# A change to a kernel

A Trainium2 kernel in raw Bass. Each change is traced through the code before it is run; then its result is given, and at the end why.

## The inputs

From the reference program:

~~~python
kernel_name = 'mk_gnn_ffn_d2_gnn_r8_9377a1'
~~~

The reference program's inputs, by name, type and shape:

~~~text
x: float32 [6250, 256]
src: int32 [100000]
dst: int32 [100000]
edge_weight: float32 [100000]
L0_gnn_w_nbr: float32 [256, 256]
L0_gnn_w_own: float32 [256, 256]
L0_gnn_bias: float32 [256]
L0_ffn_Wr: float32 [256, 8]
L0_ffn_br: float32 [8]
L0_ffn_ln_g: float32 [8, 256]
L0_ffn_ln_b: float32 [8, 256]
L0_ffn_W1: float32 [8, 256, 1024]
L0_ffn_b1: float32 [8, 1024]
L0_ffn_W2: float32 [8, 1024, 256]
L0_ffn_b2: float32 [8, 256]
L1_gnn_W: float32 [3, 256, 256]
L1_gnn_b: float32 [3, 256]
L1_gnn_gamma: float32 [3, 256]
L1_gnn_beta: float32 [3, 256]
L1_ffn_W_fx: float32 [256, 512]
L1_ffn_b_fx: float32 [512]
L1_ffn_W_x: float32 [256, 512]
L1_ffn_b_x: float32 [512]
L1_ffn_W_slice: float32 [64, 64]
L1_ffn_b_slice: float32 [64]
L1_ffn_W_q: float32 [64, 64]
L1_ffn_W_k: float32 [64, 64]
L1_ffn_W_v: float32 [64, 64]
L1_ffn_W_out: float32 [512, 256]
L1_ffn_b_out: float32 [256]
L1_ffn_temperature: float32 [1, 8, 1, 1]
~~~

## The kernel

This version passes the check below. Parts that the changes do not touch are left out, as marked.

~~~python
from contextlib import ExitStack
import concourse.bass as bass
from concourse import mybir
P = 128
F32 = mybir.dt.float32
BF16 = mybir.dt.bfloat16
F32R = mybir.dt.float32r
U8 = mybir.dt.uint8
I32 = mybir.dt.int32
U32 = mybir.dt.uint32
ALU = mybir.AluOpType
ACT = mybir.ActivationFunctionType
AX = mybir.AxisListType
EPS = 1e-5
N = 6250
D = 256
KD = D // P
NT = -(-N // P)
LAST = N - (NT - 1) * P
TG = 7
NG = NT // TG
# ... lines 22 to 33 left out
R = 32
OH = 4
AHEAD = OH - 1
Q = 4
# ... lines 38 to 40 left out
NE = 8
# ... lines 42 to 44 left out
COLS = (2 * N + NE * (P - 1)) // P
SINGLES = NE + (COLS - NE) % 2
WHOLE = (COLS - SINGLES) // 2
NBLK = WHOLE + SINGLES
SLOTS = COLS * P
FIVE = WHOLE // SINGLES
LAYERS = 3
# ... lines 52 to 58 left out
PAIRS = HEADS // 2
# ... lines 60 to 69 left out
CHAINS = 2
PC = 7
PT = NT // PC
AB, CV = 4, 3
# ... lines 74 to 85 stand in the diff
        self.AHEAD, self.LEAD = ahead, lead
        self.TD = 16 * f - 8
# ... lines 88 to 93 left out
        for t in range(0, f, 2):
            n = min(2, f - t)
            at = self.bucket_done(t + n - 1) + late
# ... lines 97 to 112 left out
        return next(k for k, (a, n, _) in enumerate(self.GROUPS) if a <= t < a + n)
# ... lines 114 to 118 left out
    return sum(1 for i in range(min(tiles, k // Q * Q + Q)) if i % ring // Q == x)
WIDE, NARROW = Pass(27, 752, 7, 10, AHEAD_MM, 0), Pass(23, 728, 10, 14, AHEAD_MM, 0)
PASSES = {1: Pass(27, 752, 7, 10, 0, 5), 2: WIDE, 3: NARROW}
F, TD, FN, TM = WIDE.F, WIDE.TD, NARROW.F, NARROW.TD
# ... lines 123 to 134 left out
PARTS = [(c, a, z) for c in ORDER for a, z in ((0, 3), (3, 5), (5, 7))]
# ... lines 136 to 139 left out
    return (sum(p.GT for p in done), sum(p.GG for p in done), sum(p.PIECES for p in done), sum(p.F for p in done))
def build(nc, ins, out, dram):
    with ExitStack() as top:
        def sb(name, shape, dt=F32, ctx=top):
            return ctx.enter_context(nc.sbuf_tensor(name, shape, dt))
        def pb(name, ctx, shape=(P, 512), dt=F32):
            return ctx.enter_context(nc.psum_tensor(name, list(shape), dt))
        def sem(name):
            return top.enter_context(nc.semaphore(name))
# ... lines 149 to 152 left out
        with ExitStack() as g:
            c.update(
# ... lines 155 to 158 left out
                dinv=sb("dinv", [P, NT], F32, g), apart=sb("apart", [P, 1], I32, g),
                mask=sb("mask", [P, 2, EG], F32, g), step_low=sb("step_low", [P, GM], F32, g), target=sb("target", [P, GGM], F32, g),
                mv=sb("mv", [P, NT, 2], F32, g), rs=sb("rs", [P, NT], F32, g),
            )
            c["ring"] = gather_ring(dram["table"], sem)
            c.update(s_clear=sem("a_clear"), s_x2=sem("a_x2"), s_hd=sem("a_hd"),
                     s_moved=[sem(f"a_moved{k}") for k in range(NG)])
# ... lines 166 to 187 left out
        stat = sb("stat_a", [P, TG, 6], F32, ctx)
        sd = sb("sd_a", [P, NT], F32, ctx)
# ... lines 190 to 212 left out
        firsts = sb("firsts", [P, P], F32, ctx)
# ... lines 214 to 220 left out
        s_const, s_clear, s_tiles, s_flat, s_acc = sem("n_const"), sem("n_clear"), sem("n_tiles"), sem("n_flat"), sem("n_acc")
# ... lines 222 to 224 left out
        s_mv, s_sd, s_rs, s_xn, s_xp, s_tab = sem("n_mv"), sem("n_sd"), sem("n_rs"), sem("n_xn"), sem("n_xp"), sem("n_tab")
# ... lines 226 to 236 left out
            return eng.tensor_scalar(xn[:, t % (4 * TG), :], c["X"][:, t, :], c["mv"][:, t, 0:1], c["rs"][:, t:t + 1],
                                     ALU.subtract, ALU.mult)
# ... lines 239 to 292 left out
            def root(g):
                act.wait_ge(s_mv, g * TG + TG)
                act.activation(sd[:, g * TG:(g + 1) * TG], c["mv"][:, g * TG:(g + 1) * TG, 1], ACT.Sqrt,
                               bias=c["eps"][:, 0:1]).then_inc(s_sd, 1)
            table = dram["table"].rearrange("(t p) d -> p t d", p=P)
            def store(g):
                act.wait_ge(s_xn, (g + 1) * ASIDE)
                act.wait_ge(s_xp, (g + 1) * (TG - ASIDE))
                o = g % 4 * TG
                act.dma_start(table[:, g * TG:(g + 1) * TG, :], xn[:, o:o + TG, :]).then_inc(s_x[g], 16)
# ... lines 303 to 445 left out
    pos_i, number, cnt, tot, off, before, now, stage, pW, pC, dst_i, ones = (t[k] for k in (
        "pos_i", "number", "cnt", "tot", "off", "before", "now", "stage", "pW", "pC", "dst_i", "ones"))
# ... lines 448 to 714 left out
        table=table, s_now=sem("s_now"), s_row=[sem(f"s_row{u}") for u in range(R // Q)],
        s_scaled=sem("s_scaled"), s_hot=sem("s_hot"), s_mm=sem("s_mm"), s_add=sem("s_add"),
    )
def steps_pool(nc, c, r, g, layer, table=None):
    table = r["table"] if table is None else table
# ... lines 720 to 730 left out
    scaled = isinstance(layer, int) and layer == 0
# ... lines 732 to 914 left out
    v.tensor_tensor(c["X"][:, t, :], c["X"][:, t, :], b["bias"][:, :], ALU.add).then_inc(q["own"], 1)
# ... lines 916 to 928 left out
    v.tensor_tensor(c["ACC"][:, t, 0:D], bank[:, 0:D], c["X"][:, t, :], ALU.add).then_inc(q["sum"], 1)
# ... lines 930 to 1000 left out
    u1, ut, lg, stat, mv, sd, rs, t8, i8 = (b[k] for k in ("u1", "ut", "lg", "stat", "mv", "sd", "rs", "t8", "i8"))
# ... lines 1002 to 1083 left out
            def root(i, k):
                t, n, _ = batch(i)
                act.wait_ge(q["mv"], t * 2 + (k * n + n))
                act.activation(sd[:, 0:n], mv[:, 0:n, 1], ACT.Sqrt, bias=c["eps"][:, 0:1]).then_inc(q["sd"], 1)
# ... lines 1088 to 1132 left out
            def sums(i):
                t, n, _ = batch(i)
                for k in range(n):
                    v.wait_ge(q["gM"], t + k + 1)
                    layer_sums(v, c, q, pL[k % 2], t + k)
# ... lines 1138 to 1167 left out
                    v.tensor_scalar(c["X"][:, t + k, :] if half else u1[:, k, :], source(t, k, half), mv[:, k, 0:1],
                                    rs[:, k:k + 1], ALU.subtract, ALU.mult).then_inc(q["x" if half else "u"], 1)
# ... lines 1170 to 1241 left out
    u1, ut, wr, br, lg, stat, mv, sd, rs, t8, i8, dsd = (
        b[k] for k in ("u1", "ut", "wr", "br", "lg", "stat", "mv", "sd", "rs", "t8", "i8", "dsd"))
# ... lines 1244 to 1334 left out
        before = sb("before", [P, P], F32, ctx)
# ... lines 1336 to 1403 left out
            v.tensor_tensor(moe["wt"][:, 1, :], moe["wt"][:, 0, :], ratio[:, :], ALU.mult)
# ... lines 1405 to 1461 left out
    M = 2 * TG
# ... lines 1463 to 1530 left out
def edges(nc, g, dram, d, n):
    k, x = n // CHAINS, n % CHAINS
    col = x * (TD // CHAINS) + k
    if n == 0:
        g.wait_ge(d["s_ix"], PLACED)
    nc.gpsimd.indirect_dma_start(
        out=dram["A"][:, :], out_offset=bass.IndirectOffsetOnAxis(ap=d["place"][:, col:col + 1], axis=0),
        in_=d["one"][:, col:col + 1], in_offset=None).then_inc(d["s_acc"][x], 16)
# ... lines 1539 to 1545 left out
def halves_before(b, ring=None):
    return sum(block_of(i)[2] for i in range(b) if ring is None or (b - i) % ring == 0)
def experts(nc, ins, dram, c, moe, d, sb, pb, sem):
    W = 3
    with ExitStack() as ctx:
# ... lines 1551 to 1561 left out
        s_w = [sem(f"e_w{q}") for q in range(W)]
# ... lines 1563 to 1607 left out
        def _(act):
            for b in range(NBLK):
                w = block_of(b)[2] * P
                for j in range(HJ // 2):
                    act.wait_ge(s_mm1, b * (HJ // 2) + j + 1)
                    for n in range(2):
                        k = 2 * j + n
                        a = act.activation(h[:, k, 0:w], pH[j][:, n * BR:n * BR + w], ACT.Gelu,
                                           bias=prm[:, b % 2, 2 * KD + k:2 * KD + k + 1])
# ... lines 1617 to 1650 left out
        def _(g):
            def tokens(b):
# ... lines 1653 to 1659 left out
            def results(b):
                _, at, n = block_of(b)
                g.wait_ge(s_y, halves_before(b + 1))
# ... lines 1663 to 1666 left out
            for b in range(4):
                tokens(b)
                if b > 1:
                    results(b - 2)
# ... lines 1671 to 1678 stand in the diff
            for b in (NBLK, NBLK + 1):
                g.wait_ge(s_tok[b % 2], 16 * halves_before(b, 2))
                g.wait_ge(s_st[b % 2], 16 * halves_before(b, 2))
# ... lines 1682 to 1684 left out
def edge_cells(v, c, d):
    ints, parts, flag, s_eq = d["ints"], d["parts"], d["flag"], d["s_eq"]
# ... lines 1687 to 1738 left out
        v.tensor_tensor(d["parts"][:, 1:3, :], d["parts"][:, 1:3, :], found, ALU.add).then_inc(s_eq, 1)
CELLED, COUNTED = 8, 8 + 4 + 4 * (SEEN // SHIFTS)
def dense_places(v, d, n):
    parts, s_eq, bucket, cell = d["parts"], d["s_eq"], d["place"][:, :].bitcast(F32), d["parts"][:, 0, :]
# ... lines 1743 to 1763 left out
class Parts:
    def __init__(self, nc, c, at, behind):
        self.behind, self.acc, self.x = behind, c["ACC"], c["X"]
        self.first, self.third = (c["x_at"] - c["acc_at"]) // 4, (at - c["acc_at"]) // 4
# ... lines 1768 to 1774 left out
    def firsts(self, a, z):
        return bass.AP(self.all, self.first + a * D, [[self.size, P], [D, z - a], [1, D]])
# ... lines 1777 to 1781 left out
def convolutions(nc, ins, out, dram, c, moe, d, sb, pb, sem):
    with ExitStack() as ctx:
        at = -(-nc.sbuf_base // 32) * 32
        c["parts"] = Parts(nc, c, at, sb("second_g", [P, NT - LT, D], F32, ctx))
        b_at = [at + k * TG * D * 4 for k in range(4)]
        w = sb("w_g", [P, LAYERS, KD, D], F32, ctx)
        vec = sb("vec_g", [P, 3, LAYERS, D], F32, ctx)
        b = dict(
            at=b_at, w=w, vec=vec, stat=sb("stat_g", [P, TG, 6], F32, ctx),
            mv=sb("mv_g", [P, TG, 2], F32, ctx), sd=sb("sd_g", [P, TG], F32, ctx), rs=sb("rs_g", [P, TG], F32, ctx),
# ... lines 1792 to 1801 left out
        ends = [sum(o[:k]) for k in range(len(o) + 1)]
        wfx, bfx, wo, bo, sums = (flat[:, ends[k]:ends[k + 1]] for k in range(len(o)))
        e.update(wfx=wfx.rearrange("p (k n) -> p k n", k=KD), bfx=bfx, wo=wo.rearrange("p (a d) -> p a d", a=PAIRS), bo=bo,
                 sums=sums.rearrange("p (a d) -> p a d", a=PAIRS),
                 near=flat[:, ends[-1]:ends[-1] + NEAR * HEADS_W].rearrange("p (t n) -> p t n", n=HEADS_W))
        bank = [pb(f"bank_g{k}", ctx) for k in range(8)]
        b.update(pS=bank[0:OH], pT=bank[4:6], pM=bank[6:8])
        with ExitStack() as own:
# ... lines 1810 to 1816 stand in the diff
        with nc.If(apart > 0):
            with ExitStack() as own:
# ... lines 1819 to 1825 stand in the diff
                b.update(z=sb("z_h", [P, 2, D], F32, own), xin=sb("xin_h", [P, 2, D], F32, own),
                         xt=sb("xt_h", [P, 2, D], F32, own))
                d.update(rows=sb("rows_h", [P, RG, D], F32, own), hot=sb("hot_h", [P, 2 * GB, LOW], F32, own),
                         mid=c["step_off"][:, 256:256 + 2 * D].bitcast(F32).rearrange("p (k d) -> p k d", k=2), spread=place,
                         piece=[nc.alloc_sbuf_tensor_at(f"piece_h{k}", [P, PC, P], U8, offset=at) for k, at in enumerate(
                             [c["moe_at"] + k * PC * P for k in range(AB - 1)] + [c["src_at"]])],
                         own=nc.alloc_sbuf_tensor_at("own_h", [P, P], F32R, offset=c["place_at"] + 8 * P),
                         counts=sb("counts_h", [P, CV, PC, P], F32R, own), bank=bank)
                d.update(parts=c["parts"])
# ... lines 1835 to 1840 left out
                         red=c["mv"][:, :, :].rearrange("p t k -> p (t k)")[:, 0:6 * HEADS].rearrange("p (u k h) -> p u k h", u=2, k=3), sdx=sb("sdx_h", [P, 2], F32, own))
# ... lines 1842 to 1860 left out
def attend_loads(sp, ins, e):
# ... lines 1862 to 1864 left out
    sp.dma_start(e["bo"], ins["L1_ffn_b_out"].rearrange("(o d) -> o d", o=1).to_broadcast([P, D])).then_inc(e["s_in"], 16)
def heads(ap):
    return ap.rearrange("p (h g) -> p h g", h=HEADS)
def per_head(ap):
    return ap.rearrange("p (h o) -> p h o", o=1).to_broadcast([P, HEADS, GS])
def moments(v, b, q, n, src):
    for u in range(TG):
        v.bn_stats(b["stat"][:, u, :], src(u)).then_inc(q["stat"], 1)
    v.wait_ge(q["stat"], n * TG + TG)
# ... lines 1874 to 1882 stand in the diff
        t = g * TG + u
        pe.wait_ge(q["xin"], l * NT + t + 1)
        if u >= 1:
            pe.wait_ge(q["xt"], l * NT + t)
        for k in range(KD):
            mm = pe.transpose(b["pT"][0][:, k * P:(k + 1) * P], b["xin"][:, u, k * P:(k + 1) * P], c["ident"][:, :])
# ... lines 1889 to 1903 left out
def nodes_scalar(act, c, b, q, l):
    with act.Fori(0, NG) as g:
# ... lines 1906 to 1911 left out
        for u in range(TG + 1):
# ... lines 1913 to 1915 left out
            if u > 0:
                t = g * TG + u - 1
                act.wait_ge(q["M"], l * NT + t + 2)
                settle(act)
                act.activation(c["ACC"][:, t, 0:D], b["pM"][(u - 1) % 2][:, 0:D], ACT.Copy,
                               scale=c["dinv"][:, bass.ds(t, 1)]).then_inc(q["h"], 1)
def nodes_sync(sp, dram, c, q, l):
    table = dram["table"].rearrange("(t p) d -> p t d", p=P)
# ... lines 1924 to 1980 stand in the diff
                pe.wait_ge(q["xin"], t + 1)
                if t >= 2:
                    pe.wait_ge(q["xt"], t - 1)
# ... lines 1984 to 1992 stand in the diff
                pe.wait_ge(q["xt"], t + 1)
                if t >= 2:
                    pe.wait_ge(q["h"], t - 1)
                for k in range(KD):
# ... lines 1997 to 2018 stand in the diff
            root(0)
# ... lines 2020 to 2074 stand in the diff
             bx=sb("bx_f", [P, PAIRS], F32, ctx), bxb=sb("bxb_f", [P, PAIRS, P], F32, ctx), bs=sb("bs_f", [P, GS], F32, ctx),
             tp=sb("tp_f", [P, HEADS], F32, ctx), rt=sb("rt_f", [P, HEADS], F32, ctx), pT=bank[0:2], pW=bank[2:4], pB=bank[0])
# ... lines 2077 to 2079 left out
def fold_sync(sp, ins, e, f):
    diag, s_in = e["diag"], f["s_in"]
    sp.wait_ge(f["s_zero"], 1)
    sp.dma_start(f["wx"][:, :, :], ins["L1_ffn_W_x"].rearrange("(k p) n -> p k n", p=P)).then_inc(s_in, 16)
    for n, name in enumerate(("L1_ffn_W_slice", "L1_ffn_W_q", "L1_ffn_W_k", "L1_ffn_W_v")):
        for a in range(2):
            sp.dma_start(diag[a * DH:(a + 1) * DH, n, a * DH:(a + 1) * DH], ins[name]).then_inc(s_in, 16)
    sp.dma_start(f["bx"][:, :], ins["L1_ffn_b_x"].rearrange("(a p) -> p a", p=P), allow_slow_non_contiguous=True).then_inc(s_in, 16)
    sp.dma_start(f["bs"][:, :], ins["L1_ffn_b_slice"].rearrange("(o g) -> o g", o=1).to_broadcast([P, GS])).then_inc(s_in, 16)
    sp.dma_start(f["tp"][:, :], ins["L1_ffn_temperature"].rearrange("o h a b -> o (h a b)").to_broadcast([P, HEADS])).then_inc(s_in, 16)
# ... lines 2090 to 2095 left out
def fold_products(pe, e, f):
    diag = e["diag"]
    pe.wait_ge(f["s_xt"], KD)
    for k in range(KD):
        for a in range(PAIRS):
            mm = pe.matmul(f["pW"][k][:, a * P:(a + 1) * P], f["wxt"][:, k, a, :], diag[:, 0, :], start=True, stop=True)
        mm.then_inc(f["s_mm"], 1)
    pe.wait_ge(f["s_v"], 1)
    for a in range(PAIRS):
        mm = pe.matmul(f["pB"][:, a * P:(a + 1) * P], f["bxb"][:, a, :], diag[:, 0, :], start=True, stop=True)
    mm.then_inc(f["s_mm"], 1)
def fold_biases(v, f):
    v.wait_ge(f["s_in"], 16 * FOLD_IN)
    for a in range(PAIRS):
        i = v.tensor_copy(f["bxb"][:, a, :], f["bx"][:, a:a + 1].to_broadcast([P, P]))
    i.then_inc(f["s_v"], 1)
    v.tensor_scalar(f["tp"][:, :], f["tp"][:, :], 0.1, 5.0, ALU.max, ALU.min).then_inc(f["s_v"], 1)
    for k in range(KD):
        v.wait_ge(f["s_T"], k + 1)
        v.tensor_copy(f["wxt"][:, k, :, :].rearrange("p a n -> p (a n)"), f["pT"][k][:, :]).then_inc(f["s_xt"], 1)
    v.wait_ge(f["s_v"], 2)
    v.reciprocal(f["rt"][:, :], f["tp"][:, :]).then_inc(f["s_v"], 1)
def fold_scales(v, e, f):
    wc, bc, rt = e["wc"], e["bc"], f["rt"]
    v.wait_ge(f["s_v"], 3)
    v.wait_ge(f["s_mm"], KD + 1)
    for h in range(HEADS):
        cols = slice(h * GS, (h + 1) * GS)
        for k in range(KD):
            v.tensor_scalar(wc[:, k, cols], f["pW"][k][:, cols], rt[:, h:h + 1], None, ALU.mult)
        i = v.tensor_tensor(bc[:, cols], f["pB"][:, cols], f["bs"][:, :], ALU.add)
    i.then_inc(f["s_v"], 1)
    v.wait_ge(f["s_v"], 4)
    for h in range(HEADS):
        cols = slice(h * GS, (h + 1) * GS)
        v.tensor_scalar(bc[:, cols], bc[:, cols], rt[:, h:h + 1], None, ALU.mult)
# ... lines 2132 to 2135 left out
def result_stats(v, c, b, q, t, n):
    v.wait_ge(q["zz"], t * 3 + n)
    settle(v)
    for k in range(n):
        v.bn_stats(b["stat"][:, k, :], c["ACC"][:, t + k, 0:D]).then_inc(q["zz"], 1)
def result_aggregates(v, b, q, t, n):
    v.wait_ge(q["zz"], t * 3 + 2 * n)
    settle(v)
    for k in range(n):
        v.bn_aggr(b["mv"][:, k, :], b["stat"][:, k, :]).then_inc(q["zz"], 1)
def result_kept(v, c, b, q, t, n):
# ... lines 2147 to 2153 stand in the diff
        @block.sync
        def _(sp):
# ... lines 2156 to 2170 stand in the diff
            steps_tensor(nc, c, r, pe, b["pS"], D, LAYERS)
        @block.scalar
        def _(act):
            with act.Fori(1, LAYERS) as l:
                nodes_scalar(act, c, b, q, l)
            with act.Fori(0, NG) as g:
                act.wait_ge(q["mv"], LAYERS * NT + g * TG + TG)
                act.activation(b["sd"][:, :], mv[:, :, 1], ACT.Sqrt, bias=c["eps"][:, 0:1]).then_inc(q["sd"], 1)
        @block.vector
        def _(v):
            def row(k, l):
                return vec[:, k, bass.ds(l, 1), :].rearrange("p o d -> p (o d)")
            def epilogue(l, g):
                n = l * NG + g
                for u in range(TG):
                    t = g * TG + u
                    v.scalar_tensor_tensor(out=z[:, u, :], in0=c["ACC"][:, t, 0:D], scalar=c["dinv"][:, bass.ds(t, 1)],
# ... lines 2188 to 2190 left out
                for u in range(TG):
                    v.scalar_tensor_tensor(out=z[:, u, :], in0=z[:, u, :], scalar=mv[:, u, 0:1], in1=row(1, l),
                                           op0=ALU.subtract, op1=ALU.mult).then_inc(q["z2"], 1)
                for u in range(TG):
# ... lines 2195 to 2200 stand in the diff
                settle(v)
                with v.Fori(0, NG) as g:
                    v.wait_ge(q["xin"], l * NT + g * TG)
# ... lines 2204 to 2210 stand in the diff
                for u in range(TG):
                    t = g * TG + u
                    v.scalar_tensor_tensor(out=c["ACC"][:, t, 0:D], in0=z[:, u, :], scalar=0.0, in1=c["X"][:, t, :],
                                           op0=ALU.max, op1=ALU.add).then_inc(q["zz"], 1)
                result_moments(v, c, b, q, g * TG, TG)
def layers_hybrid(nc, ins, dram, c, b, d, e, q):
    z, vec, xin, xt, stat, mv, sd, rs = (b[k] for k in ("z", "vec", "xin", "xt", "stat", "mv", "sd", "rs"))
    bank = d["bank"]
    pD = bank[6:8]
    pT, pM = ([bank[k][:, 0:D], bank[k][:, D:2 * D]] for k in (4, 5))
    pL, pU = bank[4], bank[5]
    pS = [bank[k][:, a * D:(a + 1) * D] for k in (1, 3) for a in range(2)]
# ... lines 2223 to 2229 stand in the diff
    LAST_OF = NARROW.GROUPS
    FLUSH = ET - 3
# ... lines 2232 to 2234 left out
    def dinv(t):
        return c["dinv"][:, t:t + 1]
# ... lines 2237 to 2248 left out
        return sum(1 for _, _, at in LAST_OF if at + TURNS < s)
    def weighed_by(s):
        return sum(1 for _, n, at in LAST_OF for u in range(n) if at + WEIGHTS + NEXT * u <= s)
# ... lines 2252 to 2286 left out
        return next(k for k in range(NP) if part(k)[0] <= t < part(k)[1])
# ... lines 2288 to 2292 left out
    with nc.Block() as block:
        @block.sync
        def _(sp):
# ... lines 2296 to 2300 left out
            def store(l, k):
                t, n, _ = PASSES[l].GROUPS[k]
                table = tables[l].rearrange("(t p) d -> p t d", p=P)
                sp.wait_ge(q["h"], l * NT + PASSES[l].FIRST[k + 1])
                sp.wait_ge(q["tab"], TAB + 16 * (TILES * (l - 1) + k))
                x = slot(l, t)
                sp.dma_start(table[:, t:t + n, :], c["ACC"][:, x:x + n, 0:D]).then_inc(q["tab"], 16)
            def rows_back(l, k):
                a, z = part(k)
                table = tables[l].rearrange("(t p) d -> p t d", p=P)
# ... lines 2311 to 2319 left out
            def final(k):
                t, n, _ = LAST_OF[k]
                sp.wait_ge(q["zz"], 3 * NARROW.FIRST[k] + n)
                sp.wait_ge(d["s_final"], FINAL + 16 * FINALS.index(k))
                x = slot(LAYERS, t)
                sp.dma_start(dram["x2"].rearrange("(p t) d -> p t d", p=P)[:, t:t + n, :], c["ACC"][:, x:x + n, 0:D]).then_inc(d["s_final"], 16)
            def finals_back():
                sp.wait_ge(d["s_final"], FINAL + 16 * len(FINALS))
                sp.wait_ge(e["s_un"], NARROW.FIRST[FINALS[-1] + 1])
                sp.dma_start(c["ACC"][:, 0:FN, 0:D], dram["x2"].rearrange("(p t) d -> p t d", p=P)[:, 0:FN, :]).then_inc(d["s_back"], 16)
            def residual(k):
# ... lines 2331 to 2337 stand in the diff
                for u in range(n):
                    o = NARROW.FIRST[k] + u
# ... lines 2340 to 2345 stand in the diff
                    while loaded < min(used(l, s - 1 - BEHIND[l]) + AB + CV - 1 if s > p.TD else earlier(l)[2] + AB, PIECED):
                        piece(loaded)
                        loaded += 1
                    for k, (t, n, at) in enumerate(p.GROUPS):
                        if l < LAYERS and s == at + 14 + BEHIND[l]:
                            store(l, k)
                        if l == LAYERS and s == at - 12:
                            if k == 0:
                                sp.wait_ge(q["M"], LAYERS * NT + 1)
# ... lines 2355 to 2387 left out
        def _(pe):
# ... lines 2389 to 2407 left out
            def dense(l, first, last):
                for m in range(first, last):
# ... lines 2410 to 2419 left out
                    sums = pD[o % 2][:, :].rearrange("p (k d) -> p k d", k=2)
# ... lines 2421 to 2483 left out
            def sliced(s):
                for k, (_, n, at) in enumerate(LAST_OF):
                    if s == at + TURNS:
                        node_turns(k)
                    for u in range(n):
                        if s == at + LOGITS + NEXT * u:
                            node_logits(k, u)
# ... lines 2491 to 2496 stand in the diff
                dense(l, 0, p.AHEAD)
                for i in range(p.GT):
# ... lines 2499 to 2504 left out
                    if l < LAYERS:
                        for k, (_, _, at) in enumerate(p.GROUPS):
# ... lines 2507 to 2526 left out
        def _(act):
            def root(l, k):
                _, n, _ = PASSES[l].GROUPS[k]
                act.wait_ge(q["mv"], l * NT + PASSES[l].FIRST[k] + n)
                act.activation(sd[:, 0:n], mv[:, 0:n, 1], ACT.Sqrt, bias=c["eps"][:, 0:1]).then_inc(q["sd"], 1)
# ... lines 2532 to 2616 left out
        def _(v):
# ... lines 2618 to 2633 left out
            def added(l, h):
                m, g = earlier(l)[1] + h, PASSES[l].TD // G + GB // G * h
                if h % 4 == 0:
                    loaded = bucket_offsets(nc, c, g, min(LOADS, EG - g))
                    offs.update({h + k: loaded[GB // G * k] for k in range(4) if GB // G * k < len(loaded)})
                v.wait_ge(d["s_spread"], m + 1)
                v.wait_ge(r["s_add"], 2 * (EG + m))
                if rested[0]:
                    v.wait_ge(d["s_third"], rested[0])
                if l == LAYERS and h == 0:
                    v.wait_ge(*back(LOADED - 1))
                add_group(c, v, lanes_bank(l, m), g, offs[h], D)
            def dense_sum(l, i):
                o = earlier(l)[3] + i
                v.wait_ge(d["s_used"], PT * (o + 1))
                if i < RINGED[l]:
                    if i < TURN:
                        v.wait_ge(q["tab"], TAB + 16 * TILES * (l - 1))
                    elif l < LAYERS:
                        v.wait_ge(q["tab"], stored(l, i - TURN))
                    else:
                        v.wait_ge(d["s_final"], FINAL + 16 * (FINALS.index(NARROW.group_of(i - TURN)) + 1))
                    v.tensor_reduce(c["ACC"][:, slot(l, i), 0:D], pD[o % 2][:, :].rearrange("p (k d) -> p d k", k=2), AX.X, ALU.add).then_inc(d["s_sum"], 2)
                else:
                    v.tensor_tensor(c["ACC"][:, i, 0:D], pD[o % 2][:, D:2 * D], c["ACC"][:, i, 0:D], ALU.add).then_inc(d["s_sum"], 1)
                    v.wait_ge(d["s_sum"], 2 * o + 1)
                    v.tensor_tensor(c["ACC"][:, i, 0:D], pD[o % 2][:, 0:D], c["ACC"][:, i, 0:D], ALU.add).then_inc(d["s_sum"], 1)
# ... lines 2661 to 2667 stand in the diff
                v.tensor_tensor(both.seconds(a, z), rows, both.firsts(a, z).bitcast(F32), ALU.subtract).then_inc(d["s_third"], 1)
                rested[0] = l * NP + k + 1
            def parts(l, s):
# ... lines 2671 to 2675 left out
            def sums(l, k):
                p = PASSES[l]
                t, n, at = p.GROUPS[k]
                v.wait_ge(r["s_add"], 2 * (EG + earlier(l)[1] + (p.GG if at >= ET else (at - p.TD) // GB - 1)))
                if t < p.F:
# ... lines 2681 to 2686 stand in the diff
            def stats(l, k):
# ... lines 2688 to 2691 left out
                for u in range(n):
                    v.bn_stats(stat[:, u, :], z[:, u, :]).then_inc(q["stat"], 1)
            def aggregates(l, k):
                _, n, _ = PASSES[l].GROUPS[k]
                v.wait_ge(q["stat"], l * NT + PASSES[l].FIRST[k] + n)
                for u in range(n):
# ... lines 2698 to 2704 stand in the diff
                for u in range(n):
                    v.scalar_tensor_tensor(out=z[:, u, :], in0=z[:, u, :], scalar=mv[:, u, 0:1], in1=row(1, l),
# ... lines 2707 to 2713 stand in the diff
                                           op0=ALU.mult, op1=ALU.add).then_inc(q["z3"], 1)
# ... lines 2715 to 2721 stand in the diff
            def result_stats(l, k):
                t, n, _ = PASSES[l].GROUPS[k]
                v.wait_ge(q["zz"], PASSES[l].FIRST[k] * 3 + n)
                for u in range(n):
                    v.bn_stats(stat[:, u, :], c["ACC"][:, slot(l, t + u), 0:D]).then_inc(q["zz"], 1)
            def result_moments(l, k):
                t, n, _ = PASSES[l].GROUPS[k]
                v.wait_ge(q["zz"], PASSES[l].FIRST[k] * 3 + 2 * n)
                for u in range(n):
                    v.bn_aggr(c["mvx"][:, t + u, :], stat[:, u, :]).then_inc(q["zz"], 1)
# ... lines 2732 to 2767 left out
                    v.tensor_scalar(un_of(k, x), c["ACC"][:, slot(LAYERS, t + x), 0:D], c["mvx"][:, t + x, 0:1], c["rsx"][:, t + x:t + x + 1],
                                    ALU.subtract, ALU.mult).then_inc(e["s_un"], 1)
# ... lines 2770 to 2783 left out
                    v.tensor_reduce(red[:, x, 1, :], heads(zs), AX.X, ALU.add).then_inc(e["s_sum"], 1)
# ... lines 2785 to 2830 left out
                v.tensor_copy(e["sums"][:, a, 0:D], pS[a])
                v.tensor_copy(e["sums"][:, a, D:AW], pL[:, a:a + 1])
# ... lines 2833 to 2836 left out
    X, wc, bc, sums = c["ACC"][:, 0:NT, 0:D], e["wc"], e["bc"], e["sums"]
# ... lines 2838 to 2847 left out
        s_sum, s_inv, s_sw, s_W, s_swt, s_S, s_zero, s_end = (e[k] for k in ("s_sum", "s_inv", "s_sw", "s_W", "s_swt", "s_S", "s_tot", "s_end"))
# ... lines 2849 to 2973 left out
    diag, sums, mo, wfx, bfx, wo = (e[k] for k in ("diag", "sums", "mo", "wfx", "bfx", "wo"))
# ... lines 2975 to 3086 left out
    X, mo, bo = c["ACC"][:, 0:NT, 0:D], e["mo"], e["bo"]
# ... lines 3088 to 3138 left out
    arrays, ins = {}, {}
# ... lines 3140 to 3142 left out
        ins[name] = nc.dram_tensor(f"in_{name}", a.shape, _mybir.dt.from_np(a.dtype), kind="ExternalInput").ap()
    out = nc.dram_tensor("out_0", (N, D), _mybir.dt.float32, kind="ExternalOutput").ap()
    dram = {name: nc.dram_tensor(name, (rows, D), _mybir.dt.float32, kind="Internal").ap()
            for name, rows in (("table", NT * P), ("table1", NT * P), ("table2", NT * P), ("tokens", NT * P), ("y", 2 * NT * P + SLOTS), ("x2", NT * P))}
    for name, shape, dt in (("sw", (P * NT, HEADS_W), F32), ("src", (E,), I32), ("dst", (E,), I32), ("weight", (E,), F32), ("rec", (P * EF, 4), F32), ("A", ((F + 1) << BUCKET, 1), U8)):
        dram[name] = nc.dram_tensor(f"kept_{name}", shape, dt, kind="Internal").ap()
# ... lines 3149 to 3151 left out
~~~

## The check

Each version is built for the chip and then run in the instruction-level simulator with its race detector on. The run must end, and the outputs must be finite and agree with the reference within bounds. A version can fail by a data race, a semaphore race, a deadlock, NaN or inf, wrong values, a read of memory that it has not written, or a refusal by the build. The simulator fills memory that was never written with NaN and refuses most reads of bytes that still belong to an earlier tile. The race detector takes semaphore waits and drains, with what follows from them, as order. Queue order serves between TensorE's matmuls and transposes, except in the row-tile case below; on another engine it does not order a compute instruction's write after an earlier compute instruction's read, whatever the distance. It also counts as data races, when nothing orders them, two engines on one PSUM bank and 32-partition quadrant, reads included; two matmuls from different row tiles of one tiling mode into one bank and quadrant; and two Pool instructions in which different Q7 cores both read or both write the same 16 partitions, the cores being counted from each operand's start partition. A wait on an engine's compute instruction covers its earlier compute instructions. Most reads of SBUF or PSUM bytes last written under another tensor's name are refused, padding included.

## Change 1, to the kernel above

~~~diff
--- before.py
+++ after.py
@@ -74,12 +74,17 @@
 ORDER = (0, 1, 2, 3, 4, 5, 6)
 AHEAD_MM = 40
 EARLY = (16, 44)
-LATE = 56
+LATE = 28
 PLACED = 1
 SEEN, SHIFTS, COUNTING = 48, 4, (4, 12, 19, 25)
 SLACK = 12
 LANES, DOUBTS, ASIDE = 6, 21, 5
 SHIFT = 10
+CHUNKS = (2, 2, 3, 4, 5, 6, 7, 7, 7, 4, 2)
+CUTS = tuple(sum(CHUNKS[:k]) for k in range(len(CHUNKS) + 1))
+NC = len(CHUNKS)
+assert CUTS[-1] == NT and max(CHUNKS) <= TG
+BY_DVE = 36
 class Pass:
     def __init__(self, f, end, late, apart, ahead, lead):
         self.F, self.END, self.LATE = f, end, late
@@ -1671,8 +1676,9 @@
             late = TD - EARLY[1] - LATE
             first = halves_before(2)
             for b in range(2, NBLK):
-                for n in range(*(late * (halves_before(x) - first) // (COLS - first) for x in (b, b + 1))):
-                    edges(nc, g, dram, d, EARLY[1] + n)
+                if b + 1 < NBLK:
+                    for n in range(*(late * (halves_before(x) - first) // (COLS - 1 - first) for x in (b, b + 1))):
+                        edges(nc, g, dram, d, EARLY[1] + n)
                 if b + 2 < NBLK:
                     tokens(b + 2)
                 results(b)
@@ -1810,7 +1816,7 @@
             b.update(xin=sb("xin_g", [P, XR, D], F32, own), xt=sb("xt_g", [P, 2, D], F32, own))
             combine(nc, ins, dram, c, moe, d, b, e, q, bank, sb, sem)
         place = d["place"][:, 0:2 * P].bitcast(F32).rearrange("p (k n) -> p k n", k=2)
-        d = dict(s_piece=c["s_moved"][0:AB], s_raw=sem("h_raw"), s_conv=sem("h_conv"), s_final=c["s_moved"][5], s_back=c["s_moved"][6], s_third=sem("h_third"),
+        d = dict(s_acc=d["s_acc"], s_piece=c["s_moved"][0:AB], s_raw=sem("h_raw"), s_conv=sem("h_conv"), s_final=c["s_moved"][5], s_back=c["s_moved"][6], s_third=sem("h_third"),
                  s_first=sem("h_first"), s_used=sem("h_used"), s_sum=sem("h_sum"), s_mid=sem("h_mid"), s_spread=sem("h_spread"))
         apart = nc.values_load(c["apart"][0:1, 0:1], min_val=0, max_val=1,
                                skip_runtime_bounds_check_because="it is the minimum of 1 and a count")
@@ -1819,7 +1825,7 @@
                 b.update({name: nc.alloc_sbuf_tensor_at(f"{name}_p", [P, TG, D], F32, offset=at)
                           for name, at in zip(("z", "xin", "xt"), b["at"])})
                 ring_tiles(c["ring"], "p", sb, own)
-                layers_apart(nc, dram, c, b, q)
+                layers_apart(nc, dram, c, b, d, q)
             slices_apart(nc, ins, dram, c, e, bank, sb)
         with nc.Else():
             with ExitStack() as own:
@@ -1874,9 +1880,9 @@
     settle(v)
     for u in range(TG):
         v.bn_aggr(b["mv"][:, u, :], b["stat"][:, u, :]).then_inc(q["mv"], 1)
-    v.wait_ge(q["sd"], n + 1)
+    v.wait_ge(q["sd"], n - NG + NC + 1)
     v.reciprocal(b["rs"][:, :], b["sd"][:, :]).then_inc(q["rs"], 1)
-    v.wait_ge(q["rs"], n + 1)
+    v.wait_ge(q["rs"], n - NG + NC + 1)
 def nodes_tensor(pe, c, b, q, l):
     w = b["w"]
     def turn(g, u):
@@ -1924,57 +1930,62 @@
     with sp.Fori(0, NG) as g:
         sp.wait_ge(q["h"], l * NT + g * TG + TG)
         sp.dma_start(table[:, bass.ds(g * TG, TG), :], c["ACC"][:, bass.ds(g * TG, TG), 0:D]).then_inc(q["tab"], 16)
+def chunk_of(t):
+    return next(g for g in range(NC) if CUTS[g] <= t < CUTS[g + 1])
 def combine(nc, ins, dram, c, moe, d, b, e, q, bank, sb, sem):
     w, vec, xin, xt, pT, pM = b["w"], b["vec"], b["xin"], b["xt"], b["pT"], b["pM"]
+    mv, rs = c["mv"], c["rs"]
     with ExitStack() as ctx:
-        mv, sd = sb("mv_c", [P, 2, TG, 2], F32, ctx), sb("sd_c", [P, 2, TG], F32, ctx)
-        rs, nb = sb("rs_c", [P, 2, TG], F32, ctx), sb("nb_c", [P, 2, TG], F32, ctx)
+        sd, nb = sb("sd_c", [P, NT], F32, ctx), sb("nb_c", [P, NT], F32, ctx)
         got = [nc.alloc_sbuf_tensor_at(f"got_c{k}", [P, 2, TG, D], F32, offset=b["at"][2 * k]) for k in range(GOT - 1)]
         got.append(sb("got_c", [P, 2, TG, D], F32, ctx))
-        s_sum, s_nb, s_w = sem("c_sum"), sem("c_nb"), sem("c_w")
+        s_sum, s_nb, s_w, s_sd, s_rs = sem("c_sum"), sem("c_nb"), sem("c_w"), q["sd"], q["rs"]
         s_got = [sem(f"c_got{h}") for h in range(GOT)]
         f = fold_tiles(bank, sb, sem, ctx)
         block = ctx.enter_context(nc.Block())
         @block.sync
         def _(sp):
             tokens = dram["y"][0:2 * NT * P, :].rearrange("(k p t) d -> p k t d", k=2, p=P)
+            w_d = ins["L1_gnn_W"].rearrange("l (k p) d -> p l k d", p=P)
             def load(g):
+                a, z = CUTS[g], CUTS[g + 1]
                 for k in range(2):
-                    sp.dma_start(got[g % GOT][:, k, :, :], tokens[:, k, g * TG:(g + 1) * TG, :]).then_inc(s_got[g % GOT], 16)
+                    sp.dma_start(got[g % GOT][:, k, 0:z - a, :], tokens[:, k, a:z, :]).then_inc(s_got[g % GOT], 16)
             load(0)
+            sp.dma_start(w[:, 0:1, :, :], w_d[:, 0:1, :, :]).then_inc(s_w, 16)
             load(1)
-            sp.dma_start(w[:, :, :, :], ins["L1_gnn_W"].rearrange("l (k p) d -> p l k d", p=P)).then_inc(s_w, 16)
             load(2)
-            fold_sync(sp, ins, e, f)
-            for k, name in enumerate(("L1_gnn_b", "L1_gnn_gamma", "L1_gnn_beta")):
-                sp.dma_start(vec[:, k, :, :], ins[name].rearrange("(o l) d -> o l d", o=1).to_broadcast([P, LAYERS, D])).then_inc(q["w"], 16)
             table = dram["table"].rearrange("(t p) d -> p t d", p=P)
             x2 = dram["x2"].rearrange("(p t) d -> p t d", p=P)
             def store(g):
-                sp.wait_ge(q["h"], g * TG + TG)
-                sp.dma_start(table[:, g * TG:(g + 1) * TG, :], c["ACC"][:, g * TG:(g + 1) * TG, 0:D]).then_inc(q["tab"], 16)
-            for g in range(NG):
-                sp.wait_ge(s_sum, (g + 1) * 2 * TG)
-                if g + GOT < NG:
+                a, z = CUTS[g], CUTS[g + 1]
+                sp.wait_ge(q["h"], z)
+                sp.dma_start(table[:, a:z, :], c["ACC"][:, a:z, 0:D]).then_inc(q["tab"], 16)
+            for g in range(NC):
+                a, z = CUTS[g], CUTS[g + 1]
+                sp.wait_ge(s_sum, 2 * z)
+                if g + GOT < NC:
                     load(g + GOT)
                 if g > 0:
                     sp.wait_ge(c["s_x2"], 16 * g)
-                sp.dma_start(x2[:, g * TG:(g + 1) * TG, :], c["X"][:, g * TG:(g + 1) * TG, :]).then_inc(c["s_x2"], 16)
-                if g > 0:
-                    store(g - 1)
-            store(NG - 1)
-            sp.wait_ge(q["tab"], 16 * NG)
-            sp.wait_ge(q["w"], 48)
+                sp.dma_start(x2[:, a:z, :], c["X"][:, a:z, :]).then_inc(c["s_x2"], 16)
+                if g > 1:
+                    store(g - 2)
+                if g == FOLD_AT:
+                    fold_sync(sp, ins, e, f)
+            store(NC - 2)
+            store(NC - 1)
+            sp.dma_start(w[:, 1:LAYERS, :, :], w_d[:, 1:LAYERS, :, :]).then_inc(q["w"], 16)
+            for k, name in enumerate(("L1_gnn_b", "L1_gnn_gamma", "L1_gnn_beta")):
+                sp.dma_start(vec[:, k, :, :], ins[name].rearrange("(o l) d -> o l d", o=1).to_broadcast([P, LAYERS, D])).then_inc(q["w"], 16)
         @block.gpsimd
         def _(g):
-            for k in range(NG):
-                for n in range(TD - LATE + k * (LATE // NG), TD - LATE + (k + 1) * (LATE // NG)):
+            for k in range(NC):
+                for n in range(TD - LATE + LATE * k // NC, TD - LATE + LATE * (k + 1) // NC):
                     edges(nc, g, dram, d, n)
                 g.wait_ge(c["s_x2"], 16 * (k + 1))
-                g.wait_ge(q["h"], k * TG + TG)
-                g.tensor_copy(c["parts"].firsts(k * TG, (k + 1) * TG), c["ACC"][:, k * TG:(k + 1) * TG, 0:D]).then_inc(c["s_hd"], 1)
-            for x in range(CHAINS):
-                g.wait_ge(d["s_acc"][x], 16 * (TD // CHAINS))
+                g.wait_ge(q["h"], CUTS[k + 1])
+                g.tensor_copy(c["parts"].firsts(CUTS[k], CUTS[k + 1]), c["ACC"][:, CUTS[k]:CUTS[k + 1], 0:D]).then_inc(c["s_hd"], 1)
         @block.tensor
         def _(pe):
             def turn(t):
@@ -1984,9 +1995,9 @@
                 for k in range(KD):
                     mm = pe.transpose(pT[t % 2][:, k * P:(k + 1) * P], xin[:, t % XR, k * P:(k + 1) * P], c["ident"][:, :])
                 mm.then_inc(q["T"], 1)
-            pe.wait_ge(s_w, 16)
             pe.matmul(pM[0][:, 0:P], c["ident"][:, :], c["ident"][:, :], start=True, stop=True).then_inc(q["M"], 1)
             turn(0)
+            pe.wait_ge(s_w, 16)
             for t in range(NT):
                 if t + 1 < NT:
                     turn(t + 1)
@@ -1997,22 +2008,22 @@
                     mm = pe.matmul(pM[t % 2][:, 0:D], xt[:, t % 2, k * P:(k + 1) * P], w[:, 0, k, :],
                                    start=(k == 0), stop=(k == KD - 1))
                 mm.then_inc(q["M"], 1)
-                if t == 2 * TG - 3:
+                if t == BY_DVE:
                     fold_turns(pe, c, f)
-                if t == 4 * TG - 3:
-                    fold_products(pe, e, f)
+            fold_products(pe, e, f)
         @block.scalar
         def _(act):
             def root(g):
-                act.wait_ge(q["mv"], g * TG + TG)
-                act.activation(sd[:, g % 2, :], mv[:, g % 2, :, 1], ACT.Sqrt, bias=c["eps"][:, 0:1]).then_inc(q["sd"], 1)
+                a, z = CUTS[g], CUTS[g + 1]
+                act.wait_ge(q["mv"], z)
+                act.activation(sd[:, a:z], mv[:, a:z, 1], ACT.Sqrt, bias=c["eps"][:, 0:1]).then_inc(s_sd, 1)
             def normalised(t):
-                g, u = t // TG, t % TG
-                act.wait_ge(s_nb, g + 1)
+                if t in CUTS:
+                    act.wait_ge(s_nb, chunk_of(t) + 1)
                 if t >= XR:
                     act.wait_ge(q["T"], t - XR + 1)
-                act.activation(xin[:, t % XR, :], c["X"][:, t, :], ACT.Identity, bias=nb[:, g % 2, u:u + 1],
-                               scale=rs[:, g % 2, u:u + 1]).then_inc(q["xin"], 1)
+                act.activation(xin[:, t % XR, :], c["X"][:, t, :], ACT.Identity, bias=nb[:, t:t + 1],
+                               scale=rs[:, t:t + 1]).then_inc(q["xin"], 1)
             def scaled(t):
                 act.wait_ge(q["M"], t + 2)
                 act.activation(c["ACC"][:, t, 0:D], pM[t % 2][:, 0:D], ACT.Copy, scale=c["dinv"][:, t:t + 1]).then_inc(q["h"], 1)
@@ -2020,55 +2031,60 @@
             normalised(0)
             normalised(1)
             for t in range(NT):
-                if t % TG == 3 and t + TG < NT:
-                    root(t // TG + 1)
+                if t + 2 < NT and t + 2 in CUTS:
+                    root(chunk_of(t + 2))
                 act.wait_ge(q["T"], t + 1)
                 if t >= 2:
                     act.wait_ge(q["M"], t)
                 act.activation(xt[:, t % 2, :], pT[t % 2][:, 0:D], ACT.Copy).then_inc(q["xt"], 1)
                 if t + 2 < NT:
                     normalised(t + 2)
-                if t > 0:
+                if 0 < t <= BY_DVE:
                     scaled(t - 1)
-            scaled(NT - 1)
         @block.vector
         def _(v):
-            def added(g):
+            def sums(g):
                 v.wait_ge(s_got[g % GOT], 32 * (g // GOT + 1))
                 for k in range(2):
-                    for u in range(TG):
-                        t = g * TG + u
+                    for t in range(CUTS[g], CUTS[g + 1]):
                         if k:
-                            v.wait_ge(s_sum, g * 2 * TG + u + 1)
-                        v.scalar_tensor_tensor(out=c["X"][:, t, :], in0=got[g % GOT][:, k, u, :], scalar=moe["wt"][:, k, t:t + 1],
+                            v.wait_ge(s_sum, CUTS[g] + t + 1)
+                        v.scalar_tensor_tensor(out=c["X"][:, t, :], in0=got[g % GOT][:, k, t - CUTS[g], :], scalar=moe["wt"][:, k, t:t + 1],
                                                in1=c["X"][:, t, :] if k else c["ACC"][:, t, 0:D],
                                                op0=ALU.mult, op1=ALU.add).then_inc(s_sum, 1)
-                v.wait_ge(s_sum, (g + 1) * 2 * TG)
-                for u in range(TG):
-                    v.bn_stats(b["stat"][:, u, :], c["X"][:, g * TG + u, :]).then_inc(q["stat"], 1)
-                v.wait_ge(q["stat"], g * TG + TG)
-                if g >= 2:
-                    v.wait_ge(s_nb, g - 1)
-                for u in range(TG):
-                    v.bn_aggr(mv[:, g % 2, u, :], b["stat"][:, u, :]).then_inc(q["mv"], 1)
+            def statistics(g):
+                a, z = CUTS[g], CUTS[g + 1]
+                v.wait_ge(s_sum, 2 * z)
+                for t in range(a, z):
+                    v.bn_stats(b["stat"][:, t - a, :], c["X"][:, t, :]).then_inc(q["stat"], 1)
+                v.wait_ge(q["stat"], z)
+                for t in range(a, z):
+                    v.bn_aggr(mv[:, t, :], b["stat"][:, t - a, :]).then_inc(q["mv"], 1)
             def scales(g):
-                v.wait_ge(q["sd"], g + 1)
-                if g >= 2:
-                    v.wait_ge(q["xin"], (g - 1) * TG)
-                v.reciprocal(rs[:, g % 2, :], sd[:, g % 2, :]).then_inc(q["rs"], 1)
-                v.wait_ge(q["rs"], g + 1)
-                v.scalar_tensor_tensor(out=nb[:, g % 2, :], in0=mv[:, g % 2, :, 0], scalar=-1.0, in1=rs[:, g % 2, :],
+                a, z = CUTS[g], CUTS[g + 1]
+                v.wait_ge(s_sd, g + 1)
+                v.reciprocal(rs[:, a:z], sd[:, a:z]).then_inc(s_rs, 1)
+                v.wait_ge(s_rs, g + 1)
+                v.scalar_tensor_tensor(out=nb[:, a:z], in0=mv[:, a:z, 0], scalar=-1.0, in1=rs[:, a:z],
                                        op0=ALU.mult, op1=ALU.mult).then_inc(s_nb, 1)
+            def scaled(t):
+                v.wait_ge(q["M"], t + 2)
+                v.tensor_scalar(c["ACC"][:, t, 0:D], pM[t % 2][:, 0:D], c["dinv"][:, t:t + 1], None, ALU.mult).then_inc(q["h"], 1)
             v.memset(e["diag"][:, :, :], 0.0).then_inc(f["s_zero"], 1)
-            added(0)
-            scales(0)
-            for g in range(1, NG):
-                added(g)
-                scales(g)
-                if g == 2:
-                    fold_biases(v, f)
-                if g == 4:
-                    fold_scales(v, e, f)
+            for g in range(NC):
+                sums(g)
+                if g > SOON:
+                    scales(g - 1)
+                statistics(g)
+                if g < SOON:
+                    scales(g)
+            scales(NC - 1)
+            v.wait_ge(q["h"], BY_DVE)
+            for t in range(BY_DVE, NT):
+                scaled(t)
+            fold_biases(v, f)
+            fold_scales(v, e, f)
+SOON, FOLD_AT = 5, 6
 GOT, XR = 3, 4
 def fold_tiles(bank, sb, sem, ctx):
     f = dict(wx=sb("wx_f", [P, KD, HEADS * DH], F32, ctx), wxt=sb("wxt_f", [P, KD, PAIRS, P], F32, ctx),
@@ -2147,7 +2163,7 @@
     v.wait_ge(q["zz"], t * 3 + 3 * n)
     settle(v)
     v.tensor_copy(c["mvx"][:, bass.ds(t, n), :], b["mv"][:, 0:n, :])
-def layers_apart(nc, dram, c, b, q):
+def layers_apart(nc, dram, c, b, d, q):
     z, vec, mv, rs = b["z"], b["vec"], b["mv"], b["rs"]
     r = c["ring"]
     with nc.Block() as block:
@@ -2156,15 +2172,19 @@
             sp.dma_start(c["X"][:, :, :], dram["x2"].rearrange("(p t) d -> p t d", p=P)).then_inc(c["s_x2"], 16)
             with sp.Fori(1, LAYERS) as l:
                 nodes_sync(sp, dram, c, q, l)
-            sp.wait_ge(q["tab"], 16 * NG * LAYERS)
+            sp.wait_ge(q["tab"], 16 * (NC + NG * (LAYERS - 1)))
+            sp.wait_ge(q["w"], 64)
+            for x in range(CHAINS):
+                sp.wait_ge(d["s_acc"][x], 16 * (TD // CHAINS))
         @block.gpsimd
         def _(g):
             with g.Fori(0, LAYERS) as l:
-                g.wait_ge(q["tab"], l * (16 * NG) + 16 * NG)
+                g.wait_ge(q["tab"], l * (16 * NG) + 16 * NC)
                 settle(g)
                 steps_pool(nc, c, r, g, l + 1, dram["table"])
         @block.tensor
         def _(pe):
+            pe.wait_ge(q["w"], 64)
             with pe.Fori(1, LAYERS) as l:
                 steps_tensor(nc, c, r, pe, b["pS"], D, l)
                 nodes_tensor(pe, c, b, q, l)
@@ -2195,6 +2215,7 @@
                     v.wait_ge(q["z2"], n * TG + u + 1)
                     v.scalar_tensor_tensor(out=z[:, u, :], in0=z[:, u, :], scalar=rs[:, u:u + 1], in1=row(2, l),
                                            op0=ALU.mult, op1=ALU.add).then_inc(q["z3"], 1)
+            v.wait_ge(q["w"], 64)
             with v.Fori(1, LAYERS) as l:
                 steps_vector(nc, c, r, v, b["pS"], D, l)
                 v.wait_ge(r["s_add"], (l + 1) * STEPS + OH)
@@ -2204,7 +2225,7 @@
                     epilogue(l - 1, g)
             steps_vector(nc, c, r, v, b["pS"], D, LAYERS)
             v.wait_ge(r["s_add"], (LAYERS + 1) * STEPS + OH)
-            v.wait_ge(c["s_x2"], 16 * NG + 16)
+            v.wait_ge(c["s_x2"], 16 * NC + 16)
             with v.Fori(0, NG) as g:
                 epilogue(LAYERS - 1, g)
                 v.wait_ge(q["z3"], (LAYERS - 1) * NT + g * TG + TG)
@@ -2223,7 +2244,7 @@
     r = c["ring"]
     tables = [dram["table"], dram["table1"], dram["table2"]]
     BEFORE = [landed(ET, ET, R, x) for x in range(RG // Q)]
-    TAB = 16 * NG
+    TAB = 16 * NC
     TILES = len(WIDE.GROUPS)
     assert all(len(p.GROUPS) == TILES for p in PASSES.values())
     PIECED = sum(p.PIECES for p in PASSES.values())
@@ -2331,7 +2352,7 @@
                 t, n, _ = LAST_OF[k]
                 if k >= 2:
                     sp.wait_ge(q["zz"], 3 * NARROW.FIRST[k - 1])
-                sp.wait_ge(c["s_x2"], 16 * (NG + k))
+                sp.wait_ge(c["s_x2"], 16 * (NC + k))
                 sp.dma_start((xin, xt)[k % 2][:, 0:n, :], dram["x2"].rearrange("(p t) d -> p t d", p=P)[:, t:t + n, :]).then_inc(c["s_x2"], 16)
             def weights(k):
                 t, n, _ = LAST_OF[k]
@@ -2340,6 +2361,8 @@
                     sp.wait_ge(e["s_swt"], o + 1)
                     sp.wait_ge(e["s_kept"], 16 * o)
                     sp.dma_start(weights_view(dram["sw"])[:, t + u, :], e["stage"][o % 2]).then_inc(e["s_kept"], 16)
+            for x in range(CHAINS):
+                sp.wait_ge(d["s_acc"][x], 16 * (TD // CHAINS))
             loaded = 0
             for l, p in PASSES.items():
                 for s in range(p.TD, ET):
@@ -2491,6 +2514,7 @@
                         if s == at + WEIGHTS + NEXT * u:
                             node_weights(k, u)
             pe.wait_ge(d["s_first"], 1)
+            pe.wait_ge(q["w"], 64)
             for l, p in PASSES.items():
                 if l == LAYERS:
                     cleared()
@@ -2661,7 +2685,8 @@
             def second_parts(l, k):
                 a, z = part(k)
                 if l == 0:
-                    v.wait_ge(c["s_hd"], PARTS[k][0] + 1)
+                    v.wait_ge(q["tab"], TAB)
+                    v.wait_ge(c["s_hd"], chunk_of(z - 1) + 1)
                 else:
                     v.wait_ge(d["s_first"], 1 + (l - 1) * NP + k + 1)
                 rows = both.place(a, z) if l > 0 and k in BACK else c["ACC"][:, a:z, 0:D]
@@ -2681,6 +2706,8 @@
                     v.wait_ge(d["s_sum"], 2 * (earlier(l)[3] + t + n))
                 if l < LAYERS:
                     v.wait_ge(q["xin"], l * NT + p.FIRST[k])
+                if l == 1 and k == 0:
+                    v.wait_ge(q["w"], 64)
                 for u in range(n):
                     v.scalar_tensor_tensor(out=z[:, u, :], in0=c["ACC"][:, slot(l, t + u), 0:D], scalar=dinv(t + u),
                                            in1=row(0, l), op0=ALU.mult, op1=ALU.add).then_inc(q["z"], 1)
@@ -2698,7 +2725,7 @@
                     v.bn_aggr(mv[:, u, :], stat[:, u, :]).then_inc(q["mv"], 1)
             def deviations(l, k):
                 _, n, _ = PASSES[l].GROUPS[k]
-                v.wait_ge(q["sd"], NG + (l - 1) * TILES + k + 1)
+                v.wait_ge(q["sd"], NC + (l - 1) * TILES + k + 1)
                 v.reciprocal(rs[:, 0:n], sd[:, 0:n]).then_inc(q["rs"], 1)
             def gains(l, k):
                 _, n, _ = PASSES[l].GROUPS[k]
@@ -2707,7 +2734,7 @@
                                            op0=ALU.subtract, op1=ALU.mult).then_inc(q["z2"], 1)
             def shifts(l, k):
                 _, n, _ = PASSES[l].GROUPS[k]
-                v.wait_ge(q["rs"], NG + (l - 1) * TILES + k + 1)
+                v.wait_ge(q["rs"], NC + (l - 1) * TILES + k + 1)
                 v.wait_ge(q["z2"], (l - 1) * NT + PASSES[l].FIRST[k] + n)
                 for u in range(n):
                     v.scalar_tensor_tensor(out=z[:, u, :], in0=z[:, u, :], scalar=rs[:, u:u + 1], in1=row(2, l),
@@ -2715,7 +2742,7 @@
             def results(l, k):
                 t, n, _ = PASSES[l].GROUPS[k]
                 v.wait_ge(q["z3"], (l - 1) * NT + PASSES[l].FIRST[k] + n)
-                v.wait_ge(c["s_x2"], 16 * (NG + k + 1))
+                v.wait_ge(c["s_x2"], 16 * (NC + k + 1))
                 for u in range(n):
                     v.scalar_tensor_tensor(out=c["ACC"][:, slot(l, t + u), 0:D], in0=z[:, u, :], scalar=0.0, in1=(xin, xt)[k % 2][:, u, :],
                                            op0=ALU.max, op1=ALU.add).then_inc(q["zz"], 1)
~~~

### Trace

1. Hunks in order.
- Constants: LATE 56 to 28; CHUNKS, CUTS, NC, BY_DVE = 36 added.
- Experts' Pool loop: scatters `edges` over all blocks but the last.
- `convolutions`: passes `s_acc` into the new `d` and into `layers_apart`.
- `moments`: the sd and rs counts become `n - NG + NC + 1`.
- `combine`: chunks of unequal size; `mv` and `rs` come from `c`; `sd_c` and `nb_c` are [P, NT]; loads of `got`, `w` and `vec` move; table and x2 stores go by chunk; Pool copies by chunk.
- PE: `s_w` wait after the first turn, `fold_turns` at t = 36, `fold_products` after the loop.
- ACT: `root` per chunk, `scaled` only up to tile 35. DVE: new order, `scaled` for tiles 36 to 48, folds last.
- `layers_apart` and `layers_hybrid`: tab, s_x2, sd, rs and s_hd counts go to NC; new waits on q["w"] and s_acc.

2. Chunk table. NT = 49 and the CHUNKS sum to 49, so the assert holds and NC = 11. CUTS = 0, 2, 4, 7, 11, 16, 22, 29, 36, 43, 47, 49. Chunk 8 is tiles 36 to 42, chunk 9 is 43 to 46, chunk 10 is 47 and 48.

3. Edge scatters. Does the experts' loop still issue a full range? For b = 2 the lower bound is 0. At b = NBLK-2 the upper bound uses `halves_before(NBLK-1)`. The denominator `COLS - 1 - first` matches it if the last block has one half, which the SINGLES naming suggests; `block_of` is left out. The combine part issues TD-28 to TD-1 over k = 0..10: `28*0//11` = 0 and `28*11//11` = 28. The range is complete. The removed Pool wait on `s_acc` reappears on SP in both branches.

4. Weights. Is layer 0's w written before use? The load of `w[:, 0:1]` increments `s_w`; PE has `pe.wait_ge(s_w, 16)` before its loop. The dummy matmul and turn(0) use only ident and xin. The later w load plus three vec loads make 64 on q["w"], the value waited for. That closes.

5. Operands of the new DVE `scaled`: one PSUM input, fp32 output to SBUF, a [P, 1] scalar. The Trainium skill on PSUM permits a VectorE read of PSUM, and one tensor input from there is within its limit. Legal.

6. First trips of the root/scale handshake. DVE g = 0: sums(0), statistics(0) gives mv = 2; `if g < SOON: scales(g)` waits sd >= 1. ACT's root(0) waits mv >= 2 and gives sd = 1. Then nb = 1, and normalised(0) and (1) run. ACT t = 0: 2 is in CUTS, so root(1) waits mv >= 4, supplied by statistics(1). This advances.

7. Middle trip. DVE g = 5: sums(5), then statistics(5), with no scales. g = 6: sums(6), then scales(5), which waits sd >= 6. ACT issues root(5) at t = 14, needing mv >= 22, already given. normalised(16) waits nb >= 6 and gets it. Can sums(6) receive its load? SP issues load(6) at g = 3, after `store(0)`, which needs h >= 2; ACT has given that. At g = 7 load(10) follows store(4), needing h >= 16, also long since given. `fold_sync` at g = 6 waits only s_zero, which DVE's first memset supplies. No cycle here.

8. Last trips, where h changes owner. ACT does `if 0 < t <= BY_DVE: scaled(t - 1)`, so the last is scaled(35) at t = 36 and ACT takes h to 36. Every later h increment comes from DVE: `for t in range(BY_DVE, NT): scaled(t)`, placed after the whole g loop and after `scales(NC - 1)`. Can DVE reach that loop while the other engines depend on h above 36?

9. DVE's side. At g = 9 it runs scales(8), waiting sd >= 9. root(8) is issued by ACT at t = 34 (t + 2 = 36), and its mv >= 43 comes from statistics(8) at g = 8. So sd = 9 arrives. statistics(9) gives mv = 47. At g = 10 it runs sums(10), then scales(9): `v.wait_ge(s_sd, g + 1)`, that is sd >= 10. The tenth increment is root(9), issued by ACT when t + 2 = 43, so t = 41.

10. PE's side. Each matmul t waits `pe.wait_ge(q["xt"], t + 1)` and `pe.wait_ge(q["h"], t - 1)`. The dummy gives M = 1, so matmul t leaves M = t + 2. Matmul 37 needs h >= 36, which ACT supplied, and leaves M = 39. Matmul 38 needs h >= 37. Only DVE's scaled(36) gives that.

11. ACT's side, with real values:
- t = 39: waits T >= 40 and M >= 39. M = 39 is there. PE's turn(39) precedes matmul 38, and its xin >= 40 was produced at t = 37, so T = 40 arrives. xt becomes 40.
- t = 40: T >= 41 is wanted. turn(40) is issued by PE at its t = 39, after matmul 38, which is held. M >= 40 is wanted as well and comes only from matmul 38. ACT stops here.
- t = 41, where root(9) would be issued, is never reached.

12. Could another increment break the ring? `s_sd` is q["sd"]; in this block only `root` increments it: root(0) plus roots at t = 0, 2, 5, 9, 14, 20, 27 and 34, nine in all. The starting value is zero, since scales(0) relies on sd >= 1 for its data. q["h"] has only the two `scaled` functions. Pool and SP merely wait on h. The cycle is:
- DVE at scales(9) waits for root(9) on ACT;
- ACT at t = 40 waits for T 41 and M 40 from PE;
- PE at matmul 38 waits for h 37 from DVE.

The DVE queue is in order, so scaled(36) cannot overtake scales(9). Even had root(9) passed, root(10) at t = 45 would close the same ring through M >= 44 at t = 44.

13. Does `fold_turns` at t = 36 alter this? It uses fold inputs loaded by SP at g = 6 and banks 0 and 1; its body is left out. It cannot supply h. `fold_products` sits after PE's loop and matches the folds at the end of DVE's list, so it adds no second cycle.

14. Remaining places, briefly. In `combine`, tab and x2 each end at 16 * 11, rs and sd each at 11, and the later constants with NC agree. `moments` for n = NG gives NC + 1 = 12, consistent. second_parts waits `chunk_of(z - 1) + 1` on s_hd, which covers the part's last tile. pM banks 6 and 7 pass from ACT to DVE with M and h waits around them, and `v.wait_ge(q["h"], BY_DVE)` orders the hand-over.

15. Weighing. No earlier certain fault is found in the printed lines. The three-engine ring in `combine` does not depend on timing: DVE withholds h from tile 36 on until the last roots exist, while the last roots lie behind tiles that need that h. The forecast is that the run stops in the combine phase with DVE, ACT and PE waiting on one another.

Verdict before the run: it deadlocks (chance of passing: 3 in 100).

### Result

The version deadlocked.

~~~text
DeadlockException: Deadlock detected!
simulate(): machine quiescent with 22 timeline(s) still parked — deadlock:
  core 0 I-25007: parked on SemWait { wait: SyncWait { sync_type: semaphore, id: 205, ant_name: Some("g_h"), wait_mode: sem_ge_imm, wait_value: Some(43), wait_reg: None }, receive_overhead_ns: 0 }
  core 0 I-25110: parked on SemWait { wait: SyncWait { sync_type: semaphore, id: 205, ant_name: Some("g_h"), wait_mode: sem_ge_imm, wait_value: Some(43), wait_reg: None }, receive_overhead_ns: 35 }
  core 0 I-25458: parked on SemWait { wait: SyncWait { sync_type: semaphore, id: 205, ant_name: Some("g_h"), wait_mode: sem_ge_imm, wait_value: Some(37), wait_reg: None }, receive_overhead_ns: 29 }
  core 0 I-25850: parked on SemWait { wait: SyncWait { sync_type: semaphore, id: 202, ant_name: Some("g_T"), wait_mode: sem_ge_imm, wait_value: Some(41), wait_reg: None }, receive_overhead_ns: 4 }
  core 0 I-26208: parked on SemWait { wait: SyncWait { sync_type: semaphore, id: 196, ant_name: Some("g_sd"), wait_mode: sem_ge_imm, wait_value: Some(10), wait_reg: None }, receive_overhead_ns: 7 }
[cut]
~~~

## Trying a fix

Steps 8 to 12 found this ring: g_h 37 is matmul 38, g_T 41 is ACT at t = 40, g_sd 10 is scales(9). Both g_h 43 waits likely belong to SP and Pool at chunk 8. Roots 9 and 10 must leave ACT before DVE owes h; moving them keeps DVE's order.

~~~diff
--- before.py
+++ after.py
@@ -2032,6 +2032,7 @@
             normalised(1)
             for t in range(NT):
-                if t + 2 < NT and t + 2 in CUTS:
-                    root(chunk_of(t + 2))
+                for g in range(1, NC):
+                    if t == min(CUTS[g] - 2, BY_DVE):
+                        root(g)
                 act.wait_ge(q["T"], t + 1)
                 if t >= 2:
~~~

Roots 1 to 8 stay where they were; roots 9 and 10 now run at t = 36. Their mv counts 47 and 49 need only loads, scales(8) and scales(9), whose sd counts precede them, so DVE reaches scaled(36) with h at 36 supplied. The new stall at t = 36 holds nothing that DVE needs before it has given mv 49. The main risk is a hidden second fault: the removed Pool wait on s_acc, or late weight loads, meeting left-out hybrid lines. Chance of passing: 77 in 100.

The patched version passed the check.

The run confirms that the ring is gone and shows no second fault; a chip was not tried. The patch cures it: DVE needs no h above 36, directly or through ACT and PE, before its own share. At t = 36 ACT now holds scaled(35) until mv 49. "Roots 9 and 10 must leave ACT before DVE owes h" is too strong: with the roots unmoved, DVE could run scaled(36) before scales(9) and scaled(37) to scaled(40) before scales(10).

## Why change 1 failed

The deciding rule comes from the code: a semaphore cycle over three in-order instruction streams. The Trainium skill calls the VectorE and ScalarE queues strict FIFO, so a chip would hang as well; not run. Before the change ACT alone raised `q["h"]`, with `scaled(t - 1)` for each tile and `scaled(NT - 1)` at the end, so no DVE wait stood in front of an increment of h.

The trace in hindsight. The forecast was right. Steps 8 to 12 decided it, and the message confirms the values 37, 41 and 10.

Step 12's remark on root(10) names a real dependency: root(10) stands behind M >= 44, so behind matmul 42 and h 41. It is not the wait on which ACT would park. With h still 36, ACT would again stop at t = 40, on T >= 41.

The counts hold: nine roots, M = 39 after matmul 37, and chunk 8 as tiles 36 to 42.

Step 3 rested on the left-out `block_of`, and step 13 left the body of `fold_turns` unseen. The patched version keeps the edge split of step 3 and `fold_turns` at t = 36, and its pass settles those doubts for the simulator.

To carry over. When the last part of a tile loop moves to another engine and sits behind that engine's earlier loop, find the highest count the first engine leaves. Then check that every wait in the earlier loop can be met with that count alone.
